# A change to a kernel

A Trainium2 kernel in raw Bass. Each change is traced through the code before it is run; then its result is given, and at the end why.

## The inputs

The reference program's inputs, by name, type and shape:

~~~text
x: float32 [8, 256, 128]
ctx_1024: float32 [8, 64, 128]
mask_SxS2_if1: int32 [256, 64]
mask_BxS2_bk0: bool [8, 64]
L0_xattn_w_sim: float32 [384]
L0_xattn_b_sim: float32 [1]
L0_xattn_W_qv: float32 [512, 128]
L0_xattn_b_qv: float32 [128]
L0_ffn_gate_w: float32 [128, 8]
L0_ffn_gate_b: float32 [8]
L0_ffn_w1: float32 [8, 128, 512]
L0_ffn_b1: float32 [8, 512]
L0_ffn_w2: float32 [8, 512, 128]
L0_ffn_b2: float32 [8, 128]
L1_xattn_Wq: float32 [128, 128]
L1_xattn_bq: float32 [128]
L1_xattn_Wk: float32 [128, 128]
L1_xattn_bk: float32 [128]
L1_xattn_Wv: float32 [128, 128]
L1_xattn_bv: float32 [128]
L1_xattn_Wo: float32 [128, 128]
L1_xattn_bo: float32 [128]
L1_ffn_bn_gamma: float32 [128]
L1_ffn_bn_beta: float32 [128]
L1_ffn_w_q: float32 [2048, 128]
L1_ffn_keys_p: float32 [8, 32, 2, 128]
L1_ffn_down: float32 [8192, 128]
L1_ffn_up: float32 [8192, 128]
L2_xattn_q_w: float32 [128, 128]
L2_xattn_q_b: float32 [128]
L2_xattn_kv_w: float32 [128, 256]
L2_xattn_kv_b: float32 [256]
L2_xattn_proj_w: float32 [128, 128]
L2_xattn_proj_b: float32 [128]
L2_ffn_router_w0: float32 [128, 32]
L2_ffn_wg0: float32 [32, 128, 64]
L2_ffn_wu0: float32 [32, 128, 64]
L2_ffn_wd0: float32 [32, 64, 128]
L2_ffn_router_w1: float32 [128, 32]
L2_ffn_wg1: float32 [32, 128, 64]
L2_ffn_wu1: float32 [32, 128, 64]
L2_ffn_wd1: float32 [32, 64, 128]
L3_xattn_Wq: float32 [128, 1024]
L3_xattn_bq: float32 [1024]
L3_xattn_Wk: float32 [128, 1024]
L3_xattn_bk: float32 [1024]
L3_xattn_Wv: float32 [128, 1024]
L3_xattn_bv: float32 [1024]
L3_xattn_Wo: float32 [1024, 128]
L3_xattn_bo: float32 [128]
L3_xattn_ln_gamma: float32 [128]
L3_xattn_ln_beta: float32 [128]
L3_ffn_gate_w: float32 [64, 128]
L3_ffn_gate_bias: float32 [64]
L3_ffn_We_gate: float32 [64, 128, 64]
L3_ffn_We_up: float32 [64, 128, 64]
L3_ffn_We_down: float32 [64, 64, 128]
L3_ffn_Ws_gate: float32 [128, 64]
L3_ffn_Ws_up: float32 [128, 64]
L3_ffn_Ws_down: float32 [64, 128]
~~~

## The kernel

This version passes the check below. Parts that the changes do not touch are left out, as marked.

~~~python
from contextlib import ExitStack
import concourse.bass as bass
from concourse import mybir
F32 = mybir.dt.float32
F32R = mybir.dt.float32r
BF16 = mybir.dt.bfloat16
I32 = mybir.dt.int32
U32 = mybir.dt.uint32
U8 = mybir.dt.uint8
ALU = mybir.AluOpType
ACT = mybir.ActivationFunctionType
AX = mybir.AxisListType
# ... lines 13 to 26 left out
E2, E3, FH = 32, 64, 64
# ... lines 28 to 31 left out
class Tally:
    def __init__(self, eng, sem):
        self.eng, self.sem, self.n = eng, sem, 0
# ... lines 35 to 70 left out
class Core:
    def __init__(self, nc, ctx, dram):
        self.nc, self.ctx, self.dram = nc, ctx, dram
        self.own_sems, self.last_sems = [], []
        self.offset = {}
        def sb(name, shape, dt=F32):
            self.offset[name] = nc.sbuf_base
            return ctx.enter_context(nc.sbuf_tensor(name, shape, dt))
        self.X = sb("X", [P, NT, D])
        self.XN = sb("XN", [P, NT, D])
        self.XT = sb("XT", [P, T])
        self.RA = sb("RA", [P, 12288])
        self.RB = sb("RB", [P, 16384])
        self.RC = sb("RC", [P, 8448])
        self.RW = sb("RW", [P, 4096])
        self.identf = sb("identf", [P, P])
        self.identb = sb("identb", [P, P], BF16)
        self.RD = sb("RD", [P, 3584])
        self.head16 = sb("head16", [P, H])
        self.head8 = sb("head8", [P, H // 2])
        self.vmask = sb("vmask", [P, 2, 32])
        self.iota = sb("iota", [P, E2])
        self.before = sb("before", [P, G3 * G3])
        self.gates = sb("gates", [P, 2 * E2 + E3])
        self.eps = sb("eps", [P, 1])
        self.root = sb("root", [P, TPB])
        self.aggr = sb("aggr", [P, NT, 2])
        self.cols = sb("cols", [P, NCOLS])
        self.rows = sb("rows", [P, NROWS])
        self.ctxT = sb("ctxT", [P, B * C])
        self.stats = sb("stats", [P, NT, 6])
        self.mom = sb("mom", [P, 8, NT])
        self.region = {"RA": self.RA, "RB": self.RB, "RC": self.RC, "RD": self.RD}
        self.PS = ctx.enter_context(nc.psum_tensor("PS", [P, 8, BLK], F32))
        self.PB = self.PS[:].bitcast(BF16)
    def rounded(self, name, region, at, width, partitions=P):
        return self.nc.alloc_sbuf_tensor_at(name, [partitions, width], F32R, offset=self.offset[region] + 4 * at)[:]
    def sem(self, name):
        self.own_sems.append(self.nc.alloc_semaphore(name=name))
        return self.own_sems[-1]
    def lasting_sem(self, name):
        return self.ctx.enter_context(self.nc.semaphore(name))
# ... lines 113 to 122 left out
def over(ap, axis, n):
    ap = ap.unsqueeze(axis)
    shape = list(ap.shape)
    shape[axis] = n
    return ap.broadcast_to(shape)
class Norm:
    def __init__(self, k, name, src, turn=True, counted=False):
        self.k, self.src, self.turn = k, src, turn
        self.counted = counted
        self.var_ready = k.sem(f"{name}_var_ready")
        self.std_ready = k.sem(f"{name}_std_ready")
        self.xn_ready = k.sem(f"{name}_xn_ready")
        self.xt_turned = k.sem(f"{name}_xt_turned")
        self.xt_ready = k.sem(f"{name}_xt_ready")
def count_tile(dve, k, src, t, added, n, paced):
    dve.wait_ge(added, n)
    if paced is not None and not isinstance(n, int):
        dve.sem_inc(paced, 1)
    return dve.bn_stats(k.stats[:, t, :], src[:, t, :])
def norm_vector(dve, k, nm, own, loaded=None, between=None):
    st, mom = k.stats, k.mom
    mean2, dif, m2, difsq, var, mean, std, rstd = (mom[:, j, :] for j in range(8))
    if not nm.counted:
        for t in range(NT):
            if loaded and t % TPB == 0:
                dve.wait_ge(loaded[t // TPB], 16)
            own.mark(dve.bn_stats(st[:, t, :], nm.src[:, t, :]))
        own.wait()
    own.mark(dve.tensor_tensor(mean2, st[:, :, 1], st[:, :, 4], ALU.add))
    own.mark(dve.tensor_tensor(dif, st[:, :, 1], st[:, :, 4], ALU.subtract))
    own.settle(dve.tensor_tensor(m2, st[:, :, 2], st[:, :, 5], ALU.add))
# ... lines 154 to 163 left out
def norm_scalar(act, k, nm, first=None, high=None):
    act.wait_ge(nm.var_ready, 1)
    act.activation(k.mom[:, 6, :], k.mom[:, 4, :], ACT.Sqrt, bias=k.eps[:, 0:1],
# ... lines 167 to 175 left out
class SplitNorm(Norm):
    def __init__(self, k, name, src, region, at, counted=False):
        super().__init__(k, name, src, counted=counted)
        self.XH, self.XL = k.rounded(f"{name}_x_high", region, at, T), k.rounded(f"{name}_x_rest", "XN", 0, T)
        self.xh_ready, self.xl_ready = k.sem(f"{name}_xh_ready"), k.sem(f"{name}_xl_ready")
# ... lines 181 to 235 left out
def loads(sp, k):
# ... lines 237 to 240 left out
    sp.dma_start(k.gates[:, 0:2 * E2], dram["router2"]).then_inc(k.small_loaded, 16)
    sp.dma_start(k.gates[:, 2 * E2:], dram["gw3"]).then_inc(k.small_loaded, 16)
# ... lines 243 to 256 left out
    sp.dma_start(k.RC[:, 3584:4608], dram["up"]).then_inc(k.keys_loaded, 16)
# ... lines 258 to 284 left out
class Pieces:
    def __init__(self, k, name, region, at, pieces, rows=P):
        self.pieces = []
        for n, (width, rest_region, rest_at) in enumerate(pieces):
            self.pieces.append((k.region[region][0:rows, at:at + width],
                                k.rounded(f"{name}_high{n}", region, at, width, rows),
                                k.rounded(f"{name}_rest{n}", rest_region, rest_at, width, rows)))
            at += width
    def cut(self, at, width):
        for piece in self.pieces:
            if at < piece[0].shape[1]:
                return tuple(a[:, at:at + width] for a in piece)
            at -= piece[0].shape[1]
    def pair(self, at, width=P):
        return self.cut(at, width)[1:]
class Split:
    def __init__(self, k, name):
        self.rounded, self.subtracted = k.sem(f"{name}_rounded"), k.sem(f"{name}_subtracted")
        self.ready, self.paced = k.sem(f"{name}_parts_split"), k.sem(f"{name}_paced")
# ... lines 304 to 306 left out
    def subtract(self, pool, n, span):
        whole, high, rest = span
        pool.wait_ge(self.rounded, n + 1)
        pool.sem_inc(self.paced, 1)
        pool.tensor_tensor(rest, whole, rest, ALU.subtract).then_inc(self.subtracted, 1)
    def finish(self, act, n, span):
        whole, high, rest = span
        act.wait_ge(self.subtracted, n + 1)
        act.sem_inc(self.paced, 1)
# ... lines 316 to 319 left out
def similarity_attention(k):
    nc, PS, RB = k.nc, k.PS, k.RB
# ... lines 322 to 358 left out
    with nc.Block() as block:
# ... lines 360 to 450 left out
            for m, span in enumerate(early_spans):
                early.finish(act, m, span)
            for m, span in enumerate(later_spans):
                later.finish(act, m, span)
        @block.tensor
        def _(pe):
            keep_busy(pe, k, HC, 16)
            norm_tensor(pe, k, nm)
            pe.wait_ge(w_ready, 1)
            for t in range(NT):
                b = t // 2
                if t % TPB == 0:
                    pe.wait_ge(nm.xt_ready, t // TPB + 1)
                pe.matmul(sim_ps[:, t, :], k.XT[:, bass.ts(t, P)], R[:, bass.ts(b, C)], start=True, stop=False)
                mm = pe.matmul(sim_ps[:, t, :], w2b, k.ctxT[:, bass.ts(b, C)], start=False, stop=True)
            mm.then_inc(sim_ready, 1)
            keep_busy(pe, k, HC, 10)
            pe.wait_ge(max_ready, 1)
            for j in range(2):
                mm = pe.transpose(PS[0:B, MT, bass.ts(j, P)], q2[:, j, :], k.identf[:])
            mm.then_inc(mt_ready, 1)
            keep_busy(pe, k, HC, 22)
            pe.wait_ge(a_ready, 1)
            for t in range(NT):
                mm = pe.transpose(PS[0:C, t // TPB, bass.ts(t % TPB, P)], sim[:, t, :], k.identf[:])
                if t % TPB == TPB - 1:
                    mm.then_inc(at_turned, 1)
            pe.wait_ge(batt_ready, 1)
            for j in range(2):
                mm = pe.transpose(PS[:, BC, bass.ts(j, B)], batt[:, bass.ts(j, P)], k.identf[0:B, 0:B])
            mm.then_inc(bc_turned, 1)
            pe.wait_ge(k.l0x_loaded, 32)
            for b in range(B):
                pe.wait_ge(at_ready, b // 2 + 1)
                mm = pe.matmul(PS[:, b // 2, bass.ts(b % 2, S)], k.ctxK[:, b, :], AT[:, bass.ts(b, S)],
                               start=True, stop=True)
                if b % 2:
                    mm.then_inc(hq_done, 1)
            pe.wait_ge(bc_ready, 1)
            for b in range(B):
                for j in range(2):
                    mm = pe.matmul(PS[:, HC, b:b + 1], k.XN[:, 2 * b + j, :], bcol[:, j, b:b + 1],
                                   start=(j == 0), stop=(j == 1))
            mm.then_inc(hc_done, 1)
            for q in range(NB):
                if q == NB - 1:
                    pe.wait_ge(w14_ready, 1)
                pe.wait_ge(hq_ready, q + 1)
                tiles = range(TPB * q, TPB * (q + 1))
                o = [PS[:, 4 + q, bass.ts(t % TPB, P)] for t in tiles]
                for t in tiles:
                    pe.matmul(o[t % TPB], HQ[:, bass.ts(t, P)], k.Wqv[:, 1, :], start=(t % TPB == 0), stop=False,
                              skip_group_check=True)
                    pe.matmul(o[t % TPB], F3[:, bass.ts(t, P)], k.Wqv[:, 2, :], start=False, stop=False,
                              skip_group_check=True)
                pe.wait_ge(w14_ready, 2 * q + 2)
                for t in tiles:
                    mm = pe.matmul(o[t % TPB], k.XT[:, bass.ts(t, P)], w14[:, t // 2, :], start=False, stop=True,
# ... lines 509 to 518 stand in the diff
    pe.matmul(out, wh, xl, start=False, stop=False)
    return pe.matmul(out, wl, xh, start=False, stop=stop)
class Ahead(Split):
    def __init__(self, k, name, pieces, width, loaded, count):
        super().__init__(k, name)
        self.pieces, self.width, self.loaded, self.count = pieces, width, loaded, count
    def span(self, i, r):
        return tuple(a[:, bass.ts(i, self.width)] for a in self.pieces[r])
class Later(Split):
    def __init__(self, k, name, first, jobs, needs):
        super().__init__(k, name)
        self.first, self.jobs, self.needs = first, jobs, needs
    def need(self, pe, what, c):
        if (what, c) in self.needs:
            pe.wait_ge(self.ready, self.needs[what, c])
class Experts:
    GATE, UP, ACC, TURN = 0, 2, 6, 7
    def __init__(self, k, name, passes, func, nm, ring, later=None, parts=False, rest_at=None, by_block=False, lag=3, early=(), pick_at=0):
        self.k, self.passes, self.func, self.parts = k, passes, func, parts
        self.nm, self.XH, self.XL, self.later = nm, nm.XH, nm.XL, later
        self.by_block, self.early = by_block, early
        self.early_spread, self.picked = k.sem(f"{name}_early_spread"), k.sem(f"{name}_picked")
        self.pick = k.RB[:, pick_at:pick_at + P * len(early)]
        region, at = ring
        self.ring = [k.region[region][:, at + BLK * n:at + BLK * (n + 1)] for n in range(SLOTS)]
        self.gate_ready = k.sem(f"{name}_gate_ready")
        self.acted = k.sem(f"{name}_acted")
        self.up_ready = k.sem(f"{name}_up_ready")
        self.multiplied = k.sem(f"{name}_multiplied")
        self.spread_loaded = [k.sem(f"{name}_spread_loaded{n}") for n in range(SLOTS)]
        self.weighted = k.sem(f"{name}_weighted")
        self.rounded = k.sem(f"{name}_hid_rounded")
        self.hidden_ready = k.sem(f"{name}_hidden_ready")
        self.down_done = k.sem(f"{name}_down_done")
        self.acc_read = k.sem(f"{name}_acc_read")
        self.out_turned = k.sem(f"{name}_out_turned")
        self.out_added = k.sem(f"{name}_out_added")
        self.paced, self.paced_count = k.sem(f"{name}_paced"), k.sem(f"{name}_paced_count")
        self.K = len(passes[0])
        self.gates = 2 if passes[0][0].up is not None else 4
        self.M = [k.RW[:, bass.ts(1 + n, BLK)] for n in range(2)]
        self.OT = k.RW[:, bass.ts(3, BLK)]
        self.lag = lag
        self.even = self.K // 4 * 4
        self.HID, self.HIGH, self.REST = [], [], []
        high = k.rounded(f"{name}_hid_high", "RB", 0, 5 * BLK)
        rest_at = rest_at or [5 * BLK + n * BLK for n in range(5)]
        rest = [k.rounded(f"{name}_hid_rest{n}", "RB", at, BLK) for n, at in enumerate(rest_at)]
        for c in range(self.K):
            slot = c % 4 if c < self.even else 4
            self.HID.append(k.RW[:, bass.ts(4 + (slot + 2) % 4 if slot < 4 else 0, BLK)])
            self.HIGH.append(high[:, bass.ts(slot, BLK)])
            self.REST.append(rest[slot])
        self.no, self.last, n = [], {}, -1
        for c, st in enumerate(passes[0]):
            n += st.spread is not None and st.fresh
            self.no.append(n)
            if st.spread is not None:
                self.last[n] = c
        self.KS = n + 1
# ... lines 579 to 585 left out
    def gate_user(self, j, c):
        return self.bank_user(j, c) if self.gates == 2 else self.slot_user(j, c)
# ... lines 588 to 593 left out
    def spread_steps(self):
        return [(g, i, c, n) for g, steps in enumerate(self.passes) for i in range(NB)
                for c, n in enumerate(self.no) if steps[c].spread is not None and steps[c].fresh]
    def blocks(self, eng, block):
        if self.parts:
            for g, steps in enumerate(self.passes):
                for i in range(NB):
                    block(g * NB + i, i, g, steps, steps if i else self.passes[max(g - 1, 0)])
            return
        for g, steps in enumerate(self.passes):
            before = self.passes[max(g - 1, 0)]
            block(g * NB, 0, g, steps, before)
            with eng.Fori(1, NB) as i:
                block(i + g * NB, i, g, steps, steps)
def j_first(j):
    return isinstance(j, int) and j == 0
def spread_early(pe, e, r):
    rows = r.WT.shape[0]
    pe.wait_ge(r.wt_ready, 1)
    pe.wait_ge(e.picked, len(e.early))
    for n, bank in enumerate(e.early):
        first, count = e.passes[0][e.last[n]].spread
        pe.matmul(e.k.PS[:, bank, :], e.pick[0:rows, bass.ts(n, P)], r.WT[:, 0:BLK], start=True, stop=True).then_inc(e.early_spread, 1)
def make_pick(dve, e):
    for n in range(len(e.early)):
        first, count = e.passes[0][e.last[n]].spread
        dve.tensor_copy(e.pick[:, bass.ts(n, P)].rearrange("p (f e) -> p f e", e=count),
                        over(e.k.identf[:, first:first + count], 1, P // count)).then_inc(e.picked, 1)
def store_early(act, e):
    for n, bank in enumerate(e.early):
        act.wait_ge(e.early_spread, n + 1)
        act.activation(e.ring[n], e.k.PS[:, bank, :], ACT.Copy).then_inc(e.spread_loaded[n], 16)
def wait_user(eng, sem, count):
    if count is not None:
        eng.wait_ge(sem, count)
def experts_tensor(pe, e, r, extra=None, late=None):
    k, K, PS = e.k, e.K, e.k.PS
    def down(j, c, st):
        pe.wait_ge(e.hidden_ready, j * K + c + 1)
        rows = slice(0, st.rows)
        product3(pe, PS[:, e.ACC, :], st.down, (e.HIGH[c][rows, :], e.REST[c][rows, :]),
                 start=(c == 0 and extra is None), stop=(c == K - 1)).then_inc(e.down_done, 1)
    def turn():
        for r in range(TPB):
            mm = pe.transpose(PS[:, e.TURN, bass.ts(r, P)], e.OT[:, bass.ts(r, P)], k.identf[:])
        mm.then_inc(e.out_turned, 1)
    def block(j, i, g, steps, before):
        first = isinstance(j, int) and j == 0
        if e.by_block:
            pe.wait_ge(e.nm.xl_ready, j + 1)
        elif first:
            pe.wait_ge(e.nm.xl_ready, NB)
        if e.later and isinstance(i, int) and i == 0 and g > 0:
            e.later.need(pe, "pass", g)
        x = (e.XH[:, bass.ts(i, BLK)], e.XL[:, bass.ts(i, BLK)])
        for c, st in enumerate(steps):
            wait_user(pe, e.weighted, e.gate_user(j, c))
            if first and e.later:
# ... lines 652 to 658 stand in the diff
                    pe.sem_inc(e.paced, 1)
                product3(pe, PS[0:st.rows, e.UP + c % 2, :], st.up, x, True, True).then_inc(e.up_ready, 1)
            if first and c == 0 and e.parts and not e.by_block:
                r.turn(pe, 0)
            if first and c == 1 and not e.by_block:
                if not e.parts:
                    route_turn(pe, k, r)
                if e.early:
                    spread_early(pe, e, r)
            if e.parts and j + 1 < NB and c == r.TURNED:
                r.turn(pe, j + 1)
            if c >= e.lag:
                if c == e.lag and known(j, 1):
                    pe.wait_ge(e.acc_read, j)
                if c == e.lag and first and not e.parts:
                    pe.wait_ge(r.wt_ready, NB)
                if c == e.lag and extra is not None:
                    pe.sem_inc(e.paced, 1)
                    extra(pe, i)
                if first and e.later:
                    e.later.need(pe, "down", c - e.lag)
                down(j, c - e.lag, steps[c - e.lag])
            elif known(j, 1):
                down(j - 1, K - e.lag + c, before[K - e.lag + c])
            if c == e.lag + 1 and known(j, 1):
                turn()
            if late:
                late(j, c)
    e.blocks(pe, block)
    last = len(e.passes) * NB - 1
    for c in range(K - e.lag, K):
        down(last, c, e.passes[-1][c])
    pe.wait_ge(e.acc_read, last + 1)
    turn()
def experts_scalar(act, e, r, late=None):
    PS, K = e.k.PS, e.K
    def copy_sum(blocks):
        act.wait_ge(e.down_done, blocks * K)
        act.activation(e.OT, PS[:, e.ACC, :], ACT.Copy).then_inc(e.acc_read, 1)
    def round_hidden(j, c, st):
        act.wait_ge(e.weighted, j * K + c + 1)
        wait_user(act, e.down_done, e.slot_user(j, c))
        act.activation(e.HIGH[c][0:st.rows, :], e.HID[c][0:st.rows, :], ACT.Copy).then_inc(e.rounded, 1)
    def block(j, i, g, steps, before):
        for c, st in enumerate(steps):
            if c == e.lag and known(j, 1):
                copy_sum(j)
            act.wait_ge(e.gate_ready, j * K + c + 1)
            gate = PS[0:st.rows, e.GATE + c % e.gates, :]
            act.activation(gate, gate, e.func, bias=st.bias).then_inc(e.acted, 1)
            if isinstance(j, int) and j == 0 and c == 1 and not e.by_block:
                if not e.parts:
                    route_store(act, e.k, r)
                elif not e.early:
                    r.store(act, 0)
                if e.early:
                    store_early(act, e)
            if e.parts and j + 1 < NB and c == r.STORED:
                r.store(act, j + 1)
            if c >= 1:
                round_hidden(j, c - 1, steps[c - 1])
            elif known(j, 1):
                round_hidden(j - 1, K - 1, before[K - 1])
            job = e.job(j, i, g, c)
            if job:
                e.later.round(act, job[1])
            job = e.job(j, i, g, c - 2)
            if job:
                e.later.finish(act, *job)
            if late:
                late(j, c)
    e.blocks(act, block)
    round_hidden(len(e.passes) * NB - 1, K - 1, e.passes[-1][K - 1])
    copy_sum(len(e.passes) * NB)
def experts_vector(dve, e, count=True, late=None):
    k, PS, K = e.k, e.k.PS, e.K
    place = lambda slots, c, st: slots[c][0:st.rows, :]
    def add_sum(block, i):
        dve.wait_ge(e.out_turned, block)
        x = k.X[:, bass.ts(i, TPB), :].rearrange("p t d -> p (t d)")
        dve.tensor_tensor(x, x, PS[:, e.TURN, :], ALU.add).then_inc(e.out_added, 1)
    def count_block(blocks, i):
        if count:
            for r in range(TPB):
                count_tile(dve, k, k.X, i * TPB + r, e.out_added, blocks, e.paced_count)
    def block(j, i, g, steps, before):
        for c, st in enumerate(steps):
            m = j * K + c
            rows = slice(0, st.rows)
            factor, n = None, e.no[c]
# ... lines 749 to 758 stand in the diff
                    dve.tensor_tensor(product, factor, up, ALU.mult).then_inc(e.multiplied, 1)
                dve.wait_ge(e.multiplied, m + 1)
                factor = product
            dve.wait_ge(e.acted, m + 1)
            wait_user(dve, e.hidden_ready, e.slot_user(j, c))
            dve.tensor_tensor(place(e.HID, c, st), factor, PS[rows, e.GATE + c % e.gates, :],
                              ALU.mult).then_inc(e.weighted, 1)
            if late:
                late(j, c)
            if c == e.lag + 2 and known(j, 1):
                add_sum(j, i - 1 if known(i, 1) else NB - 1)
            if c == e.lag + 3 and g == len(e.passes) - 1 and known(i, 1):
                count_block(j, i - 1)
    e.blocks(dve, block)
    last = len(e.passes) * NB - 1
    add_sum(last + 1, NB - 1)
    count_block(last + 1, NB - 1)
def experts_sync(sp, e, r, between=None):
    k = e.k
    if e.parts:
        r.keep(sp, 0)
    else:
        for q in range(NB):
            sp.wait_ge(r.wt_ready, q + 1)
            sp.dma_start(r.kept[:, bass.ts(q, BLK)], r.WT[:, bass.ts(q, BLK)]).then_inc(r.kept_ready[q], 16)
    for at, (g, i, c, n) in enumerate(e.spread_steps()):
        if e.parts and g == 0 and i + 1 < NB and c == r.KEPT:
            r.keep(sp, i + 1)
        if g == 0 and n == 0:
            sp.wait_ge(r.kept_ready[i], 16)
        if at < len(e.early):
            continue
        if at >= SLOTS:
            j, m = divmod(at - SLOTS, e.KS)
            sp.wait_ge(e.weighted, j * e.K + e.last[m] + 1)
        first, count = e.passes[g][c].spread
        rows = over(r.kept[first:first + count, bass.ts(i, BLK)], 0, P // count)
        sp.dma_start(e.ring[n % SLOTS], rows).then_inc(e.spread_loaded[n % SLOTS], 16)
        if between and n == 9:
            between(g * NB + i)
def experts_gpsimd(pool, e, late=None):
    def block(j, i, g, steps, before):
        for c, st in enumerate(steps):
            pool.wait_ge(e.rounded, j * e.K + c + 1)
            wait_user(pool, e.down_done, e.slot_user(j, c))
            hid, high, rest = (slots[c][0:st.rows, :] for slots in (e.HID, e.HIGH, e.REST))
            pool.tensor_tensor(rest, hid, high, ALU.subtract).then_inc(e.hidden_ready, 1)
            job = e.job(j, i, g, c + 1)
            if job:
                e.later.subtract(pool, *job)
            if late:
                late(j, c)
    e.blocks(pool, block)
class Route:
    LOGITS, TURN = 4, 4
    def __init__(self, k, name, experts, groups):
        self.k, self.E, self.G, self.R = k, experts, groups, NT * groups
        n = NT * groups * experts
        RB = k.RB
        self.rows = lambda at: RB[:, at:at + n].rearrange("p (r e) -> p r e", e=experts)
        self.L, self.W, self.T1, self.T2 = (self.rows(at) for at in (0, 1024, 2048, 3072))
        self.top = RB[:, 5632:5632 + 8 * self.R].rearrange("p (r j) -> p r j", j=8)
        self.at = RB[:, 5888:5888 + 8 * self.R].bitcast(U32).rearrange("p (r j) -> p r j", j=8)
        self.z = RB[:, 6144:6144 + self.R]
        self.rz = RB[:, 6208:6208 + self.R]
        self.WT = RB[0:groups * experts, 6272:6272 + T]
        self.kept = k.nc.dram_tensor(f"{name}_kept", (groups * experts, T), F32, kind="Internal").ap()
        self.kept_ready = [k.sem(f"{name}_kept_ready{q}") for q in range(NB)]
        self.logits_ready = k.sem(f"{name}_logits_ready")
        self.shifted = k.sem(f"{name}_route_shifted")
        self.exped = k.sem(f"{name}_route_exped")
        self.w_ready = k.sem(f"{name}_w_ready")
        self.w_turned = k.sem(f"{name}_w_turned")
        self.wt_ready = k.sem(f"{name}_wt_ready")
        self.logits = k.PS[:, self.LOGITS:self.LOGITS + 2, :].rearrange("p a f -> p (a f)")[:, 0:n]
def route_logits(pe, k, r, nm, gate, b, apart=False):
    w = r.G * r.E
    pe.wait_ge(nm.xt_ready, b + 1)
    for t in range(TPB * b, TPB * (b + 1)):
        at = t * w + (BLK - TPB * w if apart and b else 0)
        mm = pe.matmul(r.logits[:, at:at + w], k.XT[:, bass.ts(t, P)], gate, start=True, stop=True)
    if apart or b == NB - 1:
        mm.then_inc(r.logits_ready, 1)
def route_top2(dve, k, r, own, bias, renormalise):
    dve.wait_ge(r.logits_ready, 1)
    lg = r.logits.rearrange("p (r e) -> p r e", e=r.E)
    if bias is None:
        own.settle(dve.tensor_copy(r.L, lg))
    else:
        own.settle(dve.tensor_tensor(r.L, lg, over(bias, 1, r.R), ALU.add))
# ... lines 849 to 883 left out
def gelu_experts(k):
    nm, r = SplitNorm(k, "l0f", k.X, "RB", 8320, counted=True), Route(k, "l0f", E0, 1)
    w1, w2 = k.l0f_weights
    steps = [Step(w1.pair(c * P), None, w2.pair(c * P), bias=k.col("b1_0", c), spread=(c // K0, 1),
                  fresh=(c % K0 == 0))
             for c in range(E0 * K0)]
    ex = Experts(k, "l0f", [steps], ACT.Gelu, nm, ("RD", 0), lag=4)
# ... lines 891 to 918 left out
class KeyProducts:
    PARTS = {NT - 2: (0, 7), NT - 1: (7, 12), NT: (12, 2 * NH)}
    BANK = 0
    def __init__(self, k):
        self.k = k
        self.w_q = k.RC[:, 0:2048].rearrange("p (n d) -> p n d", n=2 * NH)
        self.keysT = k.RC[:, 2048:2560].rearrange("p (n c) -> p n c", n=2 * NH)
        self.Wf = k.RC[:, 4608:5120]
        self.wf_ready = k.sem("l1f_wf_ready")
# ... lines 928 to 938 left out
def narrow_attention(k, n, wa, mask, per_tile, before=None, ahead=None, products=None):
    nc, PS, RB = k.nc, k.PS, k.RB
# ... lines 941 to 959 left out
    TURN, PV, OUT, KB = 4, 6, 7, 7
# ... lines 961 to 965 left out
    with nc.Block() as block:
# ... lines 967 to 972 left out
        def _(dve):
# ... lines 974 to 983 left out
            for u in range(2):
                for a in range(2):
                    rows, cols = slice(C * a, C * a + C), slice(8 * (2 * u + a), 8 * (2 * u + a) + 8)
                    bias = bv[rows, :].rearrange("p (t e) -> p t e", t=4)[:, :, cols]
                    dve.tensor_tensor(V[rows, :, :, u, cols], v_ps[rows, :, :, cols], over(bias, 1, B),
# ... lines 989 to 1021 left out
        def _(act):
            act.preload_act_table(ACT.Sqrt)
            act.wait_ge(nm.var_ready, 1)
            act.activation(k.mom[:, 6, :], k.mom[:, 4, :], ACT.Sqrt, bias=k.eps[:, 0:1],
# ... lines 1026 to 1028 left out
            for h in range(H // 4):
                act.activation(Kh[:, :, h, :], PS[:, KB, :].rearrange("p (b c) -> p b c", b=B), ACT.Identity,
                               bias=masked_bk[:, h:h + 1], scale=k.head8[:, h:h + 1]).then_inc(k_placed, 1)
# ... lines 1032 to 1034 left out
            def store_q(q):
                act.wait_ge(q_ready, q + 1)
                act.activation(QT[:, bass.ts(q, BLK)], PS[:, q, :], ACT.Identity,
                               bias=k.col(f"bq{n}")).then_inc(q_stored, 1)
# ... lines 1039 to 1154 left out
def product_keys(k):
    nc, PS, RA, RB, RC = k.nc, k.PS, k.RA, k.RB, k.RC
# ... lines 1157 to 1165 left out
    up = RC[:, 3584:4608].rearrange("p (n c) -> p n c", n=8)
# ... lines 1167 to 1183 left out
    with nc.Block() as block:
        @block.vector
        def _(dve):
# ... lines 1187 to 1198 left out
            def picks(n, r):
                dve.wait_ge(s_stored, n + 1)
                dve.sem_inc(paced, 1)
# ... lines 1202 to 1206 left out
                dve.sem_inc(paced, 1)
# ... lines 1208 to 1243 left out
        def _(act):
# ... lines 1245 to 1247 left out
            act.activation(bstd[:, 0:1], mv[:, 1:2], ACT.Sqrt, bias=k.eps[:, 0:1]).then_inc(bn_std, 1)
# ... lines 1249 to 1252 left out
            def batch_normed(n, r):
                if known(n, 2):
                    act.wait_ge(s_ready, n - 1)
                act.activation(xb[r], k.XT[:, bass.ts(n, P)], ACT.Identity, bias=shift[:, 0:1],
# ... lines 1257 to 1298 left out
        def _(pe):
# ... lines 1300 to 1307 left out
            def halves(n, r, z=None):
                pe.wait_ge(xb_ready, n + 1)
                if z is not None:
# ... lines 1311 to 1319 left out
            def output(n, r):
# ... lines 1321 to 1323 left out
                for c in range(8):
                    mm = pe.matmul(PS[:, OUT, 0:D], M[r][:, bass.ts(c, P)], up[:, c, :],
# ... lines 1326 to 1353 left out
def attention_2(k):
# ... lines 1355 to 1360 left out
    n = 3 * E2 * FH
# ... lines 1362 to 1365 left out
class BlockRoute(Route):
# ... lines 1367 to 1369 left out
    def __init__(self, k, name):
        super().__init__(k, name, E2, 2)
        self.n = TPB * self.G
        rows = lambda a: a.rearrange("p (r e) -> p r e", e=self.E)
        self.W, self.L = rows(k.XT[:, 0:NT * 2 * E2]), rows(k.XT[:, NT * 2 * E2:2 * NT * 2 * E2])
        self.T1, self.T2 = rows(k.RB[:, 5120:5376]), rows(k.RB[:, 5376:5632])
        self.most = k.RB[:, 6176:6176 + self.R]
        self.W0, self.L0 = rows(k.RB[:, 0:256]), rows(k.RB[:, 256:512])
        self.logits = k.PS[:, 4:7, :].rearrange("p a f -> p (a f)")
        self.l_ready = k.sem(f"{name}_l_ready")
# ... lines 1380 to 1407 left out
        elif piece in (2, 3):
# ... lines 1409 to 1444 left out
def silu_experts(k):
    nm, r = SplitNorm(k, "l2f", k.X, "RB", 8320, counted=True), BlockRoute(k, "l2f")
    n = E2 * FH
# ... lines 1448 to 1458 left out
    for g, w in enumerate((k.l2f_first, second)):
        passes.append([Step(*(w.pair(m * n + c * P) for m in range(3)), spread=(E2 * g + 2 * c, 2))
# ... lines 1461 to 1463 left out
    with k.nc.Block() as block:
# ... lines 1465 to 1511 left out
        def _(pe):
            norm_tensor(pe, k, nm, behind=lambda b: route_logits(pe, k, r, nm, k.gates[:, 0:2 * E2], b, apart=True))
            experts_tensor(pe, ex, r)
class StaggeredNorms:
    TURN = (7, 4, 4, 4)
    def __init__(self, k, region, at):
        self.k = k
        self.XH = k.rounded("l3f_x_high", region, at, T)
        self.XL = k.rounded("l3f_x_rest", "XN", 0, T)
        s = lambda what: k.sem(f"l3f_{what}")
        self.post_var, self.post_root = s("post_var_ready"), s("post_root_ready")
        self.post_scaled, self.beta_added, self.post_added = s("post_scaled"), s("beta_added"), s("post_added")
        self.var, self.root = s("var_ready"), s("root_ready")
        self.xn_ready, self.xt_turned = s("xn_ready"), s("xt_turned")
        self.xt_ready, self.xh_ready, self.xl_ready = s("xt_ready"), s("xh_ready"), s("xl_ready")
# ... lines 1527 to 1544 left out
    def scale(self, act, src, q):
        for t in range(TPB * q, TPB * (q + 1)):
            mm = act.activation(self.k.XN[:, t, :], src[:, t, :], ACT.Identity, bias=self.k.mom[:, 5, t:t + 1],
# ... lines 1548 to 1591 left out
class GroupedRoute(Route):
# ... lines 1593 to 1597 left out
    def __init__(self, k, name):
        super().__init__(k, name, E2, 2)
        n = TPB * E3
        self.W = [k.RB[:, 11072 + n * q:11072 + n * (q + 1)] for q in range(NB)]
        self.L = [k.XT[:, 2 * n * q:2 * n * q + n] for q in range(NB)]
        self.T1, self.T2 = k.RB[:, 10240:10496], k.RB[:, 10496:10752]
        self.top = k.RB[:, 10752:10784].rearrange("p (t j) -> p t j", j=8)
        self.z, self.rz = k.RB[:, 10784:10788], k.RB[:, 10788:10792]
        self.small = k.RB[:, 10816:10816 + 8 * TPB * G3].rearrange("p (n g) -> p n g", n=8)
        self.WT = k.RA[0:E3, 5376:7424]
        self.unsquashed = k.sem(f"{name}_unsquashed")
        self.logits = [k.PS[:, 7 if q == 0 else 5, 0:n] for q in range(NB)]
    def score(self, pe, nm, gate, q):
# ... lines 1611 to 1614 left out
        for t in range(TPB):
            mm = pe.matmul(self.logits[q][:, bass.ts(t, E3)], self.k.XT[:, bass.ts(TPB * q + t, P)], gate, start=True,
# ... lines 1617 to 1647 left out
        elif piece in (2, 4):
# ... lines 1649 to 1680 left out
            own.settle(dve.tensor_tensor(T1, T1, T2, ALU.not_equal))
        elif piece == 19:
            own.settle(dve.tensor_tensor(W, W, T1, ALU.mult))
        elif piece == 20:
            own.settle(dve.tensor_reduce(z, tokens(W), AX.X, ALU.add))
        elif piece == 21:
            own.settle(dve.tensor_scalar(z, z, 1e-20, None, ALU.add))
            own.settle(dve.reciprocal(rz, z))
            own.settle(dve.tensor_scalar(rz, rz, 2.5, None, ALU.mult))
        elif piece == 22:
            dve.tensor_tensor(tokens(W), tokens(W), over(rz, 2, E3), ALU.mult).then_inc(r.w_ready, 1)
    def turn(self, pe, q):
        pe.wait_ge(self.w_ready, q + 1)
        for t in range(TPB):
            mm = pe.transpose(self.k.PS[0:E3, self.BANK[q], bass.ts(t, P)],
                              self.W[q][:, bass.ts(t, E3)], self.k.identf[:])
        mm.then_inc(self.w_turned, 1)
    def store(self, act, q):
        act.wait_ge(self.w_turned, q + 1)
        act.activation(self.WT[:, bass.ts(q, BLK)], self.k.PS[0:E3, self.BANK[q], :],
                       ACT.Copy).then_inc(self.wt_ready, 1)
    def keep(self, sp, q):
        sp.wait_ge(self.wt_ready, q + 1)
        sp.dma_start(self.kept[:, bass.ts(q, BLK)], self.WT[:, bass.ts(q, BLK)]).then_inc(self.kept_ready[q], 16)
def attention_3_and_experts(k):
    nc, PS, RA, RB, RW = k.nc, k.PS, k.RA, k.RB, k.RW
    nm, sn, r = Norm(k, "l3x", k.X, counted=True), StaggeredNorms(k, "RB", 8192), GroupedRoute(k, "l3f")
    s = lambda what: k.sem(f"l3x_{what}")
    vec, biased = s("vector"), s("biased")
    folded, rest_made = s("query_weights_folded"), s("rest_made")
    k_ready, k_stored = s("k_ready"), s("k_stored")
    m_ready, m_stored = s("m_ready"), (s("m_stored_scalar"), s("m_stored_vector"))
    v_ready, v_stored, vw_ready, vw_stored = s("v_ready"), s("v_stored"), s("vw_ready"), s("vw_stored")
    score_ready, shifted = s("score_ready"), s("shifted")
    exped, summed, normed, p_turned, p_stored = s("exped"), s("summed"), s("normed"), s("p_turned"), s("p_stored")
    out_ready, out_added = s("out_ready"), s("out_added")
    wq, wk, wv, wo = (RA[:, bass.ts(n, 1024)].rearrange("p (c m) -> p c m", c=8) for n in range(4))
    KT = RB[:, 0:4096].rearrange("p (c n) -> p c n", c=8)
    VT = RB[:, 4096:8192].rearrange("p (c n) -> p c n", c=8)
    VW = RB[:, 8192:16384].rearrange("p (b j d) -> p b j d", b=B, d=D)
    VW_unit = RB[:, 8192:16384].rearrange("p (b h i f) -> p b i h f", b=B, h=2, i=2)
    MK = [RA[:, 4096:8192].rearrange("p (c n) -> p c n", c=8), KT]
    SS = [RA[:, 1024:2048], RA[:, 0:1024], RW[:, 0:HC], RW[:, HC:2 * HC]]
    PT = [RW[:, 2 * HC:3 * HC], RA[:, 2048:3072]]
    top, tot, rec = ([RW[:, at + H * r:at + H * (r + 1)] for r in range(4)] for at in (3584, 3648, 3712))
    rest = RW[:, 3776:3777]
    TURN, OUT = 4, 6
    pair = lambda n: PS[:, n:n + 2, :].rearrange("p a f -> p (a f)")
    score, turn_ps = [pair(0), pair(2)], pair(TURN)
    shared = range(NT // 2 + 1, NT // 2 + 5)
    vw_ps, out_ps = PS[:, TURN:TURN + 2, 0:2 * D], [PS[:, OUT + (t % 2 if t not in shared else 0), 0:D] for t in range(NT)]
    heads = lambda a: a.rearrange("p (h c) -> p h c", c=C)
    k.l3f_first = Pieces(k, "l3f_first", "RC", 0, [(3584, "RA", 8192), (3584, "RD", 0)])
    ahead = Ahead(k, "l3f_first", [k.l3f_first.cut(at, 1792) for at in range(0, 7168, 1792)], 448, k.l3f_loaded, 80)
    n = E3 * FH
    tail = Pieces(k, "l3f_tail", "RC", 7168, [(1024, "RA", 0)])
    down = Pieces(k, "l3f_down", "RB", 4096, [(n, "RA", 1024)])
    own_in = Pieces(k, "l3f_own_in", "RC", 2 * n, [(2 * FH, "RA", 5120)])
# ... lines 1739 to 1745 stand in the diff
    number = {c: m + 1 for m, c in enumerate(at_step)}
    needs = {("down", 0): 1, ("down", 8): 2, ("down", 12): 3, ("down", 16): 4, ("down", 20): 5, ("in", 24): 6,
             ("down", 24): 7, ("in", 28): 8, ("down", 28): 9, ("in", 32): 11}
    def jobs(j, i, g, c):
        return (number[c], at_step[c]) if isinstance(j, int) and j == 0 and c in at_step else None
    later = Later(k, "l3f_later", [down.cut(0, 1024)], jobs, needs)
    out_stored = k.lasting_sem("out_stored")
    ex = Experts(k, "l3f", [steps], ACT.Silu, sn, ("RB", 12288), later, parts=True,
                 rest_at=[14336, 14848, 15360, 15872, 2560], by_block=True)
    gps = k.sem("l3f_gpsimd")
    gate_w = k.gates[:, 2 * E2:2 * E2 + E3]
    with nc.Block() as block:
        @block.sync
        def _(sp):
            sp.wait_ge(k.keys_loaded, 64)
            sp.wait_ge(k.att_loaded, 64)
            sp.dma_start(k.RC[:, 0:4096], k.dram["wg3"]).then_inc(k.l3f_loaded, 16)
            sp.dma_start(k.RC[:, 4096:8192], k.dram["wu3"]).then_inc(k.l3f_loaded, 16)
            sp.dma_start(k.RC[:, 8192:8256], k.dram["wgs3"]).then_inc(k.l3f_loaded, 16)
            sp.dma_start(k.RC[:, 8256:8320], k.dram["wus3"]).then_inc(k.l3f_loaded, 16)
            sp.dma_start(k.RC[0:FH, 8320:8448], k.dram["wds3"]).then_inc(k.l3f_loaded, 16)
            sp.wait_ge(vw_ready, 2 * B)
            sp.dma_start(k.RB[:, 4096:8192], k.dram["wd3"]).then_inc(k.l3d_loaded, 16)
            ov = k.out.rearrange("b (j p) d -> p (b j) d", p=P)
            def store(q):
                sp.wait_ge(ex.out_added, q + 1)
                tiles = slice(TPB * q, TPB * (q + 1))
                sp.dma_start(ov[:, tiles, :], k.X[:, tiles, :]).then_inc(out_stored, 16)
            def store_last(j):
                if j >= 1:
                    store(j - 1)
            sp.wait_ge(out_added, 12)
            experts_sync(sp, ex, r, between=store_last)
            store(NB - 1)
            sp.wait_ge(out_stored, 16 * NB)
        @block.vector
        def _(dve):
            own = Tally(dve, vec)
            def fold_queries():
                dve.wait_ge(k.l3x_loaded, 64)
                own.settle(dve.tensor_tensor(wq[:, :, 1:D], wq[:, :, 1:D], over(wq[:, :, 0], 2, D - 1),
                                             ALU.subtract))
                at, _ = COLS["bq3"]
                dve.tensor_copy(wq[:, :, 0], k.cols[:, at:at + 8]).then_inc(folded, 1)
                dve.tensor_scalar(rest, k.identf[:, 0:1], -1.0, 1.0, ALU.mult, ALU.add).then_inc(rest_made, 1)
            norm_vector(dve, k, nm, own, between=fold_queries)
            for c in range(8):
                dve.wait_ge(m_ready, c + 1)
                dve.tensor_copy(MK[1][:, c, :], PS[:, 3 + 2 * (c % 2), :]).then_inc(m_stored[1], 1)
            dve.wait_ge(nm.xt_turned, NB)
            dve.wait_ge(nm.xn_ready, NT)
            dve.tensor_tensor(k.XN[:], k.XN[:], over(k.row("bo3"), 1, NT), ALU.add).then_inc(biased, 1)
            def add_out(t):
                dve.wait_ge(out_ready, t + 1)
                if t == 0:
                    dve.wait_ge(biased, 1)
                dve.tensor_tensor(k.XN[:, t, :], k.XN[:, t, :], out_ps[t], ALU.add).then_inc(out_added, 1)
            def total(t):
# ... lines 1804 to 1855 left out
        def _(act):
            act.wait_ge(nm.var_ready, 1)
            act.activation(k.mom[:, 6, :], k.mom[:, 4, :], ACT.Sqrt, bias=k.eps[:, 0:1],
# ... lines 1859 to 1863 left out
            for c in range(8):
                act.wait_ge(k_ready, c + 1)
                act.activation(KT[:, c, :], PS[:, 6 + c % 2, :], ACT.Identity,
                               bias=k.col("bk3", c)).then_inc(k_stored, 1)
# ... lines 1868 to 1871 left out
            for q in range(NB):
                act.wait_ge(nm.xt_turned, q + 1)
                act.activation(k.XT[:, bass.ts(q, BLK)], PS[:, q, :], ACT.Identity, bias=k.identf[:, 0:1],
                               scale=rest).then_inc(nm.xt_ready, 1)
            def store_v(c):
                act.wait_ge(v_ready, c + 1)
                act.activation(VT[:, c, :], PS[:, 4 + c % 4, :], ACT.Identity,
                               bias=k.col("bv3", c)).then_inc(v_stored, 1)
# ... lines 1880 to 2088 left out
def layouts(v):
# ... lines 2090 to 2092 left out
    pairs = lambda w: c(w.reshape(-1, 2, D, FH).transpose(2, 0, 3, 1).reshape(D, -1))
    pairs_down = lambda w: c(w.reshape(-1, 2, FH, D).transpose(2, 1, 0, 3).reshape(P, -1))
# ... lines 2095 to 2113 left out
    a["up"] = c(v["L1_ffn_up"][:NE].reshape(NE // P, P, D).transpose(1, 0, 2).reshape(P, NE // P * D))
# ... lines 2115 to 2140 left out
def kernel(**inputs):
# ... lines 2142 to 2148 left out
    for name, a in arrays.items():
        dram[name] = nc.dram_tensor(f"in_{name}", a.shape, _mybir.dt.from_np(a.dtype), kind="ExternalInput").ap()
# ... lines 2151 to 2154 left out
~~~

## The check

Each version is built for the chip and then run in the instruction-level simulator with its race detector on. The run must end, and the outputs must be finite and agree with the reference within bounds. A version can fail by a data race, a semaphore race, a deadlock, NaN or inf, wrong values, a read of memory that it has not written, or a refusal by the build. The simulator fills memory that was never written with NaN and refuses most reads of bytes that still belong to an earlier tile. The race detector takes semaphore waits and drains, with what follows from them, as order. Queue order serves between TensorE's matmuls and transposes, except in the row-tile case below; on another engine it does not order a compute instruction's write after an earlier compute instruction's read, whatever the distance. It also counts as data races, when nothing orders them, two engines on one PSUM bank and 32-partition quadrant, reads included; two matmuls from different row tiles of one tiling mode into one bank and quadrant; and two Pool instructions in which different Q7 cores both read or both write the same 16 partitions, the cores being counted from each operand's start partition. A wait on an engine's compute instruction covers its earlier compute instructions. Most reads of SBUF or PSUM bytes last written under another tensor's name are refused, padding included.

## Change 1, to the kernel above

~~~diff
--- before.py
+++ after.py
@@ -509,10 +509,11 @@
                                    skip_group_check=True)
                 mm.then_inc(out_done, 1)
 class Step:
-    def __init__(self, gate, up, down, bias=0.0, spread=None, fresh=True):
+    def __init__(self, gate, up, down, bias=0.0, spread=None, fresh=True, stacked=False):
         self.gate, self.up, self.down, self.bias = gate, up, down, bias
         self.spread, self.fresh = spread, fresh
-        self.rows = gate[0].shape[1]
+        self.stacked = stacked
+        self.rows = down[0].shape[0]
 def product3(pe, out, w, x, start, stop):
     (wh, wl), (xh, xl) = w, x
     pe.matmul(out, wh, xh, start=start, stop=False)
@@ -652,7 +653,13 @@
                 e.later.need(pe, "in", c)
             if st.rows < P:
                 pe.sem_inc(e.paced, 1)
-            product3(pe, PS[0:st.rows, e.GATE + c % e.gates, :], st.gate, x, True, True).then_inc(e.gate_ready, 1)
+            if st.stacked:
+                both = PS[0:2 * st.rows, e.GATE + c % e.gates, :]
+                pe.matmul(both, st.gate[0], x[0], start=True, stop=False).then_inc(e.up_ready, 1)
+                pe.matmul(both, st.gate[0], x[1], start=False, stop=False)
+                pe.matmul(both, st.gate[1], x[0], start=False, stop=True).then_inc(e.gate_ready, 1)
+            else:
+                product3(pe, PS[0:st.rows, e.GATE + c % e.gates, :], st.gate, x, True, True).then_inc(e.gate_ready, 1)
             if st.up is not None:
                 wait_user(pe, e.multiplied, e.bank_user(j, c))
                 if st.rows < P:
@@ -749,10 +756,12 @@
             if st.spread is not None:
                 dve.wait_ge(e.spread_loaded[n % SLOTS], j * (16 * e.KS // SLOTS) + 16 * (n // SLOTS + 1))
                 factor = e.ring[n % SLOTS]
-            if st.up is not None:
-                dve.wait_ge(e.up_ready, m + 1)
+            if st.up is not None or st.stacked:
+                dve.wait_ge(e.gate_ready if st.stacked else e.up_ready, m + 1)
                 wait_user(dve, e.weighted, e.bank_user(j, c))
                 up, product = PS[rows, e.UP + c % 2, :], e.M[c % 2][rows, :]
+                if st.stacked:
+                    up = PS[st.rows:2 * st.rows, e.GATE + c % e.gates, :]
                 if factor is None:
                     dve.tensor_copy(product, up).then_inc(e.multiplied, 1)
                 else:
@@ -1739,7 +1748,7 @@
     own_down = Pieces(k, "l3f_own_down", "RC", 2 * n + 2 * FH, [(D, "RA", 5248)], FH)
     pair = lambda at: k.l3f_first.pair(at) if at < 7168 else tail.pair(at - 7168)
     steps = [Step(pair(c * P), pair(n + c * P), down.pair(c * P), spread=(2 * c, 2)) for c in range(2 * PAIRS)]
-    steps.append(Step(own_in.pair(0, FH), own_in.pair(FH, FH), own_down.pair(0)))
+    steps.append(Step(own_in.pair(0, 2 * FH), None, own_down.pair(0), stacked=True))
     at_step = {2: down.cut(1024, 512), 4: down.cut(1536, 512), 7: down.cut(2048, 512), 10: down.cut(2560, 512),
                13: tail.cut(0, 512), 16: down.cut(3072, 512), 19: tail.cut(512, 512), 22: down.cut(3584, 512),
                25: own_in.cut(0, 2 * FH), 28: own_down.cut(0, D)}
~~~

### Trace

1. Hunks in order.
 - `Step`: adds `stacked`; `rows` now comes from `down[0].shape[0]` instead of `gate[0].shape[1]`.
 - `experts_tensor`: a stacked step writes `PS[0:2*rows, GATE + c % gates]` with three matmuls. The first increments `up_ready`, the third `gate_ready`.
 - `experts_vector`: a stacked step waits on `gate_ready` and takes `up` from `PS[rows:2*rows, GATE...]`.
 - Layer 3: the shared step becomes `own_in.pair(0, 2*FH)`, no `up`, `stacked=True`.

2. Is `rows` still right for every step? The layer 3 pair steps use `down.pair(c * P)`, a `Pieces` of default `rows=P`, giving 128 as before. The shared step uses `own_down`, made with `FH`, so 64, the old value. In layer 2 the three weights of a step are cut from one object at `m * n + c * P`. `k.l2f_first`'s construction is left out; gate, up and down share its partition count there, and the gate contraction over D needs 128. The layer 0 `w2` construction is left out too. `w2.pair(c * P)` is used by `down` with `e.HIGH[c][rows, :]`, and its contraction had to match the old 128 rows, so its shape[0] is 128.

3. Shapes of the stacked step. `own_in` covers RC columns 8192 to 8319 (2n = 8192). `wgs3` is loaded to 8192:8256 and `wus3` to 8256:8320, so columns 0..63 are gate and 64..127 are up. `cut(0, 128)` lies inside the single piece of width 128. The stationary operand is [128, 128], the moving one [128, 512], the output `PS[0:128, bank, 0:512]`, exactly one bank. The output's upper 64 partitions are the up product and the lower 64 the gate product. The terms wh·xh, wh·xl, wl·xh match `product3`.

4. Are the weights split in time? Job 25 splits `own_in.cut(0, 2 * FH)`, all 128 columns, both high and rest. With the first span counted as 1, jobs 2, 4, 7, 10, 13, 16, 19, 22, 25, 28 are 2 to 11. `("in", 32): 11` thus covers both `own_in` (10) and `own_down` (11). `e.later.need(pe, "in", c)` stands before the changed matmuls in the first block, and later blocks follow it on the same engine. With 32 pair steps the shared step is c = 32 and K = 33, consistent with those needs.

5. Bank reuse before the write. `gates` is 2, since `passes[0][0].up` is not None, so c = 32 takes bank 0. Its previous user is c = 30, which used all 128 partitions. PE first runs `wait_user(pe, e.weighted, e.gate_user(j, c))`, and `gate_user` is `bank_user` here. The body of `bank_user` is left out, but c = 30 already occupied quadrants 0 and 1 of this bank, and the same wait covers its whole instruction, including quadrants 2 and 3. Does `start=True` now clear more `has_written` bits to any harm? It clears bank 0 in all four quadrants; no other group is open in bank 0, since the accumulating sum is in bank 6.

6. Semaphore counts. In block 0 at c = 32, `up_ready` goes from 32 to 33 on the first matmul, and `gate_ready` from 32 to 33 on the third. Could DVE read `up` half accumulated, because `up_ready` fires early? Its wait is `e.gate_ready if st.stacked`, at m + 1 = 33, so it starts after the third matmul. In block 1, c = 0 waits for `up_ready` 34; that needs its own up product. In a middle block, j = 2, the stacked step brings both to 99; in the last, j = 3, to 132. One engine makes all of these increments in program order, so no wait can be met by a different one.

7. Concurrent access to bank 0. After `gate_ready`, ACT runs in place on `PS[0:64, 0, :]` while DVE runs `tensor_copy(product, up)` on `PS[64:128, 0, :]`. Is that a bank conflict? ACT touches quadrants 0 and 1, DVE quadrants 2 and 3. The Trainium skill, page "PSUM — Partial Sum Buffer", states that different quadrants of one bank may be accessed at the same time and measured clean. The bytes are disjoint as well. DVE's later read of `PS[0:64, 0, :]` comes after `dve.wait_ge(e.acted, m + 1)`.

8. Is the copy legal? It has one PSUM input of 64 partitions from 64 and an SBUF output `M[0][0:64, :]` from partition 0, both fp32. Starts 64 and 0 are quadrant starts and neither range crosses partition 127. The hang clause of the skill's page "VectorE: DVE Perf Modes" needs two SBUF tensor inputs in the earlier instruction, and in the later one two as well or one in a 2-port perf mode; this copy's only input is in PSUM. The multiply reads `factor` at SBUF partition 0 and PSUM partition 0, as before.

9. Reuse of `M[0]`: its last reader is the multiply of c = 30, and `wait_user(dve, e.weighted, e.bank_user(j, c))` precedes the copy. The copy increments `multiplied`, and `dve.wait_ge(e.multiplied, m + 1)` orders the multiply after it.

10. Removed waits. PE no longer waits `multiplied` at c = 32, and no longer writes UP bank 2 there. The next writer of bank 2 is c = 0 of the next block, which has its own `wait_user(pe, e.multiplied, e.bank_user(j, c))`; the copy still increments `multiplied`, so its count is reached. The next writer of bank 0 is also that c = 0. Its count for `weighted` must include the previous block's c = 32, which used gate bank 0 before the change too. `weighted` for c = 32 is signalled after the DVE wait on `multiplied`, so the copy of quadrants 2 and 3 is finished by then.

11. One `paced` increment per block disappears with the up branch. No printed line waits on `e.paced`; its remaining users are increments. Whether a hidden line counts it is not shown.

12. Downstream, `HID`, `HIGH` and `REST` still use rows 0:64, and `own_down.pair(0)` has 64 rows, so the down product is unchanged. Gelu and pair steps have `stacked=False` and keep their path. `parts=True` unrolls blocks, so no register count is involved.

13. Weighing. Values, counts and bytes all agree. The riskiest new access is the DVE copy of `PS[64:128, 0, :]` beside ACT's in-place activation; `dve.wait_ge(e.gate_ready ...)` orders it after PE, and the quadrant split separates it from ACT. The reuse of bank 0 closes with `wait_user(pe, e.weighted, ...)`. The remaining doubt lies in left-out lines. The forecast is a pass.

Verdict before the run: it passes the check (chance of passing: 90 in 100).

### Result

The version passed the check. It also gave the right result on a Trainium2 chip.

## Why change 1 passed

A near version failed with a semaphore race:

~~~text
SemaphoreRace: DVE (I-13026) waits for semaphore $223 l3f_up_ready >= 32, which can be met by PE (I-16722) (incremented it to 32) and also by PE (I-16734) (incremented it to 33): on hardware the wait may pass after either.
~~~

From that version to this one:

~~~diff
--- before.py
+++ after.py
@@ -654,9 +654,12 @@
             if st.rows < P:
                 pe.sem_inc(e.paced, 1)
-            both = st.gate[0].shape[1]
-            product3(pe, PS[0:both, e.GATE + c % e.gates, :], st.gate, x, True, True).then_inc(e.gate_ready, 1)
             if st.stacked:
-                pe.sem_inc(e.up_ready, 1)
-            elif st.up is not None:
+                both = PS[0:2 * st.rows, e.GATE + c % e.gates, :]
+                pe.matmul(both, st.gate[0], x[0], start=True, stop=False).then_inc(e.up_ready, 1)
+                pe.matmul(both, st.gate[0], x[1], start=False, stop=False)
+                pe.matmul(both, st.gate[1], x[0], start=False, stop=True).then_inc(e.gate_ready, 1)
+            else:
+                product3(pe, PS[0:st.rows, e.GATE + c % e.gates, :], st.gate, x, True, True).then_inc(e.gate_ready, 1)
+            if st.up is not None:
                 wait_user(pe, e.multiplied, e.bank_user(j, c))
                 if st.rows < P:
~~~

The tightest place is the extra count on `up_ready` in the stacked step, needed so that later waits of `m + 1` still match. In the near version, `pe.sem_inc(e.up_ready, 1)` supplied it. The message shows DVE's wait for 32, which belongs to c = 31 of block 0. It could be met by the increment to 32 (the up product of c = 31) or by the one to 33, which by the count is that `sem_inc` at c = 32.

The deciding rule is in the Trainium skill, page "PSUM — Partial Sum Buffer": a sequencer-only instruction waits only for earlier instructions to be dispatched, while an update attached to an engine instruction fires on its completion. A bare increment can therefore overtake the matmuls of c = 31, and DVE could read an unfinished up product. That harm on the chip was not run.

Here the count rides on a matmul: `pe.matmul(both, st.gate[0], x[0], start=True, stop=False).then_inc(e.up_ready, 1)`. Matmuls complete in program order, so 33 implies that the one giving 32 is done. It fires before the stacked sum is complete, which is harmless, because DVE takes that sum under `e.gate_ready if st.stacked`. ACT and DVE then share bank 0 only in different quadrants, 0 to 1 against 2 to 3.

The trace in hindsight. The forecast was right. Step 6 decided it: it recounted `up_ready` (33, 99, 132) and saw that DVE waits on `gate_ready`.

Its closing reason is false: "One engine makes all of these increments in program order, so no wait can be met by a different one". In the near version PE also issued every increment in program order, and the wait for 32 could be met by the one to 33. What protects the count is that each increment is attached to a matmul.

Steps 5 and 10 rested on the left-out body of `bank_user`, step 2 on the left-out weight construction, and step 11 on unseen uses of `paced`. The pass settles these for the checker, and the chip run gave the right result.

To carry over. When a TensorE step drops an instruction but must keep its semaphore count, check that the replacement increment is attached to a matmul, or that a bare `sem_inc` is ordered after the wait it could meet or after the increments which that wait counts, and that the reader of the data waits on the group's last matmul.
